# A change to a kernel

A Trainium2 kernel in raw Bass. Each change is traced through the code before it is run; then its result is given, and at the end why.

## The inputs

The reference program's inputs, by name, type and shape:

~~~text
x: float32 [32, 128, 128]
ctx_2048: float32 [32, 128, 256]
itok_Bx1_68_817: int32 [32, 1]
g_xattn: float32 [1]
g_ffn: float32 [1]
L0_xattn_b: float32 [128]
L0_ffn_wi: float32 [512, 128]
L0_ffn_bi: float32 [512]
L0_ffn_wo: float32 [128, 512]
L0_ffn_bo: float32 [128]
L0_ffn_lora_A: float32 [8, 16, 128]
L0_ffn_lora_B: float32 [8, 512, 16]
L0_ffn_gate_w: float32 [8, 128]
L0_ffn_gate_b: float32 [8]
~~~

## The kernel

This version passes the check below. Parts that the changes do not touch are left out, as marked.

~~~python
from contextlib import ExitStack
import concourse.bass as bass
from concourse import mybir
ALU = mybir.AluOpType
ACT = mybir.ActivationFunctionType
AX = mybir.AxisListType
F32 = mybir.dt.float32
F32R = mybir.dt.float32r
BF16 = mybir.dt.bfloat16
I32 = mybir.dt.int32
MASK = -1.0e12
EPS = 1.0e-5
QPART = [0, 0, 1, 1, 0, 2]
KPART = [0, 1, 0, 1, 2, 0]
STEP = 8
# ... lines 16 to 18 left out
def flamingo(nc, x, ctx, seq_len, g_xattn, g_ffn, b, wi, bi, wo, bo, lora_a, lora_b, gate_w, gate_b, out):
    B, S, D = x.shape
    H = 16
    DH = D // H
    F = wi.shape[0]
    E, R, _ = lora_a.shape
    FC = F // 128
    PAIRS = B // 2
    QUADS = B // 4
    SLOTS = 4
    HP = H // 2
    ROWS = 2 * DH
    CH = 4
    G = 4
    GT = 4
    GROUPS = B // GT
    UW = E * R + E
    LINES = 2
    NV = 4
    es = ExitStack()
    with es:
        def sb(name, shape, dt):
            return es.enter_context(nc.sbuf_tensor(name, shape, dt))
# ... lines 42 to 45 left out
        X = sb("X", [128, B, D], F32)
        KV = sb("KV", [128, B, 2 * D], F32)
        ident = sb("ident", [128, 128], F32)
        identb = sb("identb", [128, 128], BF16)
        zerosb = sb("zerosb", [ROWS, 512], BF16)
        half_neg = sb("half_neg", [128, B], F32)
# ... lines 52 to 88 left out
        gw_in = sb("gw_in", [E, D], F32)
        wiT = sb("wiT", [128, FC, 128], F32)
        woT = sb("woT", [128, FC, 128], F32)
        bT = sb("bT", [128, FC, 128], F32)
        wi_part = sb("wi_part", [128, 2, FC, 128], F32R)
        b_part = sb("b_part", [128, 2, FC, 128], F32R)
        agT = sb("agT", [128, UW], F32)
        bi_col = sb("bi_col", [128, FC], F32)
        nbi_col = sb("nbi_col", [128, FC], F32)
        bi_wide = sb("bi_wide", [128, FC, 128], F32)
        bo_rows = sb("bo_rows", [128, D], F32)
# ... lines 100 to 110 stand in the diff
        lexp = sb("lexp", [128, GT, E], F32)
        lsum = sb("lsum", [128, GT], F32)
        score = sb("score", [128, GT, E], F32)
        top = sb("top", [128, 2, GT], F32)
        tie = sb("tie", [128, GT, E], F32)
        key = sb("key", [128, GT], F32)
        hot = sb("hot", [128, 2, GT, E], F32)
        hot_diff = sb("hot_diff", [128, GT, E], F32)
        gate = sb("gate", [128, 2, GT], F32)
# ... lines 120 to 128 stand in the diff
        h1 = sb("h1", [128, FC, 512], F32)
        hsum = sb("hsum", [128, FC, 512], F32)
        res = sb("res", [128, 2, GT, D], F32)
        bank = [psum(f"bank{i}", [128, 512], F32) for i in range(7)]
        bank_max = psum("bank_max", [128, 1024], BF16)
        sc1 = bank[0:2]
        sc2 = bank[2:4]
        o_acc, qk_t, o_t = bank[4:7]
        bank_out = bank_max[:, :].bitcast(F32)
# ... lines 138 to 152 left out
        s_xadd = sem("s_xadd")
# ... lines 154 to 163 left out
        s_wT = sem("s_wT")
        s_wTc = sem("s_wTc")
# ... lines 166 to 187 left out
        s_mTc = sem("s_mTc")
        s_sc2 = sem("s_sc2")
        s_exp = sem("s_exp")
        s_vpad = sem("s_vpad")
        s_pv = sem("s_pv")
        s_oc = sem("s_oc")
        s_oT = sem("s_oT")
        s_norm = sem("s_norm")
        s_stat2 = sem("s_stat2")
        s_pow2 = sem("s_pow2")
        s_xh2 = sem("s_xh2")
        s_xT = sem("s_xT")
        s_xTc = sem("s_xTc")
        s_ug = sem("s_ug")
# ... lines 202 to 205 left out
        s_uTc = sem("s_uTc")
        s_w_lo = sem("s_w_lo")
        s_x_hi = sem("s_x_hi")
        s_x_lo = sem("s_x_lo")
# ... lines 210 to 214 left out
        s_o = sem("s_o")
        s_fin = sem("s_fin")
        s_gated = sem("s_gated")
        s_base = sem("s_base")
        s_out = [sem("s_out0"), sem("s_out1")]
# ... lines 220 to 230 stand in the diff
        ONES = 1.0 + 16256 / 8388608
        BN_AT = []
        for lo, hi in BATCHES[:4]:
            BN_AT += [2 * lo + k + 1 for k in range(hi - lo)]
# ... lines 235 to 252 left out
        def products(p, r):
            s, t, c0 = (p // 2) % SLOTS, (p // 2) % 2, 256 * (p % 2)
            dst = stack[r:r + STEP * (ROWS - 1) + 1:STEP, s, :, :].rearrange("p h (s c) -> p h s c", s=2)
            first, step = QPART[r], PARTS + KPART[r] - QPART[r]
            return dst[:, :, :, c0:c0 + 256], part[:, t, first:first + step + 1:step, c0:c0 + 256]
        def halves(t):
            return t.rearrange("p (s c) -> p s c", s=2)
        def v_window(n, c, g):
            at = (c * G + g) * 32
            return vpad[:, n % NV, at:at + 32]
        def v_column(u):
            return 2 * DH * (u % 2)
        def chunk_bank(i):
# ... lines 266 to 271 stand in the diff
        @block.sync
        def _(sp):
            ctx_t = ctx.rearrange("b s d -> s b d")
            x_t = x.rearrange("b s d -> s b d")
            def load_k(k):
                lo, hi = BATCHES[k]
                sp.dma_start(KV[:, lo:hi, 0:D], ctx_t[:, lo:hi, 0:D]).then_inc(s_kv[k], 16)
            def load_v(lo, hi):
                sp.dma_start(KV[:, lo:hi, D:2 * D], ctx_t[:, lo:hi, D:2 * D]).then_inc(s_v[0 if lo == 0 else 1], 16)
            def load_kv(k):
                lo, hi = BATCHES[k]
                sp.dma_start(KV[:, lo:hi, :], ctx_t[:, lo:hi, :]).then_inc(s_kv[k], 16)
            def load_x(k):
                lo, hi = BATCHES[k]
                sp.dma_start(X[:, lo:hi, :], x_t[:, lo:hi, :]).then_inc(s_x[k], 16)
            def rows(s, r, lo, hi):
                return stack[r:r + STEP * (ROWS - 1) + 1:STEP, s, :, lo:hi]
            def clear_max(Q):
                if Q >= SLOTS:
                    sp.wait_ge(s_sc2, 4 * CH * (Q - SLOTS + 1))
                else:
                    sp.wait_ge(s_ones[Q], FILLS[Q])
# ... lines 294 to 312 left out
            def load_weights(k):
                if k == 0:
                    sp.dma_start(wi_in[:, :, :], wi.rearrange("(c p) d -> p c d", p=128)).then_inc(s_w, 16)
                if k == 1:
                    sp.dma_start(wo_in[:, :], wo).then_inc(s_w, 16)
                if 2 <= k < 2 + FC:
                    c = k - 2
                    sp.dma_start(b_in[:, c, :, :],
                                 lora_b[:, c * 128:(c + 1) * 128, :].rearrange("e p r -> p e r")).then_inc(s_w, 16)
                if k == 6:
                    sp.dma_start(a_in[:, :], lora_a.rearrange("e r d -> (e r) d")).then_inc(s_w, 16)
                    sp.dma_start(gw_in[:, :], gate_w).then_inc(s_w, 16)
                if k == 7:
                    with nc.allow_non_contiguous_dma(reason="512 biases to columns, once"):
                        sp.dma_start(bi_col[:, :], bi.rearrange("(c p) -> p c", p=128)).then_inc(s_w, 16)
                    sp.dma_start(bo_rows[:, :], bo.rearrange("(o k) -> o k", o=1).to_broadcast([128, D])).then_inc(s_w, 16)
                    sp.dma_start(gb_rows[:, :], gate_b.rearrange("(o k) -> o k", o=1).to_broadcast([128, E])).then_inc(s_w, 16)
# ... lines 330 to 354 left out
            for q in range(PAIRS + 1):
# ... lines 356 to 360 left out
                if q + 3 < PAIRS:
# ... lines 362 to 365 left out
                if 0 <= q - 1 < PAIRS:
                    max_to_stack(q - 1)
# ... lines 368 to 380 stand in the diff
            pool.memset(zerosb[:, :].bitcast(F32), 0.0).then_inc(s_zeros, 1)
            pool.memset(slot_words(0)[:, 2048:4096], ONES).then_inc(s_ones[0], 1)
            pool.memset(ident[:, :], 0.0).then_inc(s_ident, 1)
            pool.wait_ge(s_ident, 1)
            pool.affine_select(out=ident[:, :], in_=ident[:, :], compare_op=ALU.not_equal, fill=1.0, base=0,
# ... lines 386 to 397 left out
            def bias_sum():
# ... lines 399 to 402 left out
                pool.tensor_scalar(mask_rows[:, :], key_id[:, :], seq_colf[:, 0:1], MASK, ALU.is_ge,
                                   ALU.mult).then_inc(s_bias, 1)
# ... lines 405 to 434 left out
            def normalise(p):
                pool.wait_ge(s_qmul, batch_of(2 * p) - 1)
                pool.wait_ge(s_qkT, p - 1)
                for i in range(2):
                    pool.tensor_scalar(xhat[:, p % 2, i, :].rearrange("p (a d h) -> p a d h", a=2, d=DH),
                                       X[:, 2 * p + i, :].rearrange("p (a h d) -> p a d h", a=2, d=DH),
                                       mv[:, 2 * p + i, 0:1], qmul[:, 2 * p + i:2 * p + i + 1],
                                       ALU.subtract, ALU.mult).then_inc(s_xhat, 1)
            def place_v(n):
# ... lines 444 to 452 left out
                dst = vpad[:, n % NV, :].rearrange("p (b c g w) -> p b g c w", b=2, c=2, g=G)
                for c in range(2):
                    pool.tensor_copy(dst[:, :, :, c, v_column(c):v_column(c) + DH], v[:, :, :, c, :]).then_inc(s_vpad, 1)
            def third_part(p):
# ... lines 457 to 459 left out
                pool.tensor_tensor(pair_part(2, p), halves(rest[:, p % 2, :]), pair_part(1, p),
                                   ALU.subtract).then_inc(s_t3, 1)
            def split_max(p):
                src = negmax[:, p % 2, :, :].rearrange("p i (a h) -> p i a h", a=2)
# ... lines 464 to 466 left out
                pool.wait_ge(s_max, 2 * CH * (p + 1))
# ... lines 468 to 471 left out
                pool.tensor_copy(parts[:, :, :, 0, :], src).then_inc(s_msplit, 1)
                pool.wait_ge(s_msplit, o + 1)
                pool.tensor_tensor(rest_of, src, parts[:, :, :, 0, :], ALU.subtract).then_inc(s_msplit, 1)
# ... lines 475 to 477 left out
                pool.tensor_tensor(parts[:, :, :, 2, :], rest_of, parts[:, :, :, 1, :],
                                   ALU.subtract).then_inc(s_msplit, 1)
# ... lines 480 to 491 stand in the diff
                if g == 0:
                    pool.wait_ge(s_shift, 3)
                else:
                    pool.wait_ge(s_fin, NFIN * g)
# ... lines 496 to 501 stand in the diff
            power(0)
            bias_sum()
# ... lines 504 to 509 left out
            normalise(2)
# ... lines 511 to 518 left out
            pool.iota(first[:, :], pattern=[[-1, E]], base=E, channel_multiplier=0,
                      allow_small_or_imprecise_dtypes=True).then_inc(s_first, 1)
            power(3)
            for q in range(PAIRS + 3):
                if 0 <= q - 1 < PAIRS:
                    split_max(q - 1)
                if q + 4 < PAIRS:
# ... lines 526 to 533 stand in the diff
                    place_v(2 * q - 3)
                if q + 4 < PAIRS:
# ... lines 536 to 558 stand in the diff
            act.dma_start(seq_row[:, :], seq_len.rearrange("b o -> o b").to_broadcast([128, B])).then_inc(s_seq, 16)
            act.dma_start(b_rows[:, :], b.rearrange("(o k) -> o k", o=1).to_broadcast([B, S])).then_inc(s_b, 16)
# ... lines 561 to 568 left out
            def copy_line(Q):
                act.wait_ge(s_lineT, Q + 1)
                act.activation(bias_line[:, 512 * Q:512 * Q + 512], bank[4 + 2 * Q][0:ROWS, :], ACT.Copy).then_inc(s_line, 1)
# ... lines 572 to 603 left out
            def copy_weights(i):
                dst = (wiT, woT, bT)[i][:, :, :].rearrange("p c f -> p (c f)") if i < 3 else agT[:, :]
                act.wait_ge(s_wT, i + 1)
                act.activation(dst, qk_t[:, 0:dst.shape[1]], ACT.Copy).then_inc(s_wTc, 1)
                if i in (0, 2):
                    hi = (wi_part, None, b_part)[i][:, 0, :, :].rearrange("p c f -> p (c f)")
                    act.activation(hi, qk_t[:, :], ACT.Copy).then_inc(s_wTc, 1)
            def first_part(p):
# ... lines 612 to 614 left out
                act.activation(pair_part(0, p), halves(transposed(p)[:, :]), ACT.Copy).then_inc(s_t1, 1)
            def second_part(p):
                act.wait_ge(s_rest, p + 1)
                act.activation(pair_part(1, p), halves(rest[:, p % 2, :]), ACT.Copy).then_inc(s_t2, 1)
            def exps(n, c):
# ... lines 620 to 623 left out
                act.activation(probs[:, i % 4, :], sc2[i % 2][:, :], ACT.Exp).then_inc(s_exp, 1)
            def copy_o(n):
                act.wait_ge(s_pv, CH * (n + 1))
                if n >= 4:
                    act.wait_ge(s_oT, n - 3)
                act.activation(o_rows[:, n % 4, :], o_acc[:, 256 * (n % 2):256 * (n % 2) + 256], ACT.Copy).then_inc(s_oc, 1)
            def copy_max(p):
                act.wait_ge(s_mT, p + 1)
# ... lines 632 to 665 stand in the diff
                if g >= 1:
                    act.wait_ge(s_hs, i - FC + 1)
                act.activation(h1[:, c, :], chunk_bank(i)[:, :], ACT.Relu,
                               bias=bi_col[:, c:c + 1]).then_inc(s_h1, 1)
# ... lines 670 to 688 left out
            for q in range(PAIRS + 3):
                for i in range(2):
                    n = 2 * q + i - LAG
                    for c in range(CH):
# ... lines 693 to 712 left out
                        if (q, i, c) == (1, 1, 2):
                            ones_in_slot(3, 3)
# ... lines 715 to 738 stand in the diff
                if g + 2 < GROUPS:
                    copy_xT(g + 2)
                relu(g, 1)
                if g + 1 < GROUPS:
# ... lines 743 to 750 stand in the diff
                    gate_exp(g + 2)
        @block.tensor
        def _(pe):
            pe.wait_ge(s_ident, 2)
            def transpose_weights(k):
                if k == 0:
# ... lines 757 to 770 stand in the diff
                               b_in[:, c, :, :].rearrange("p e r -> p (e r)"))[k]
                        mm = pe.transpose(qk_t[:, c * 128:(c + 1) * 128], src, ident[:, :])
                mm.then_inc(s_wT, 1)
# ... lines 774 to 781 left out
            def transpose_q(p):
# ... lines 783 to 786 left out
                for i in range(2):
                    mm = pe.transpose(transposed(p)[:, i * 128:(i + 1) * 128], xhat[:, p % 2, i, :], ident[:, :])
                mm.then_inc(s_qkT, 1)
            def place_bias(Q):
# ... lines 791 to 793 left out
                for j in range(4):
                    for i in range(PARTS):
                        mm = pe.matmul(bank[4 + 2 * Q][0:ROWS, j * 128:(j + 1) * 128],
# ... lines 797 to 828 left out
            def transpose_max(p):
# ... lines 830 to 834 left out
                for i in range(2):
                    mm = pe.transpose(bank_max[:, i * 128:(i + 1) * 128], max_part[:, p % 2, i, :], identb[:, :])
                mm.then_inc(s_mT, 1)
            def weigh_v(n, c):
                i = CH * n + c
                if c == 0:
                    pe.wait_ge(s_vpad, 2 * (n + 1))
                    if n == 0:
                        pe.wait_ge(s_line, LINES)
                    else:
                        pe.wait_ge(s_oc, n)
                pe.wait_ge(s_exp, i + 1)
                c0 = 256 * (n % 2) + 128 * (c // 2)
                for j in range(G):
                    mm = pe.matmul(o_acc[32 * j:32 * j + 32, c0:c0 + 128], v_window(n, UNITS2[c], j),
                                   probs[:, i % 4, j * 128:(j + 1) * 128], start=(c % 2 == 0),
                                   stop=(c % 2 == 1))
                mm.then_inc(s_pv, 1)
            def transpose_o(n):
                pe.wait_ge(s_oc, n + 1)
                if n >= 2 and n % 2 == 0:
                    pe.wait_ge(s_norm, NNORM * (n // 2))
                for i in range(2):
                    at = 256 * (n % 2) + 128 * i
                    mm = pe.transpose(o_t[:, at:at + 128], o_rows[:, n % 4, i * 128:(i + 1) * 128], ident[:, :])
                mm.then_inc(s_oT, 1)
            def transpose_x(g):
# ... lines 862 to 873 stand in the diff
                if g >= 1:
                    pe.wait_ge(s_u, 4 * g)
                else:
# ... lines 877 to 894 stand in the diff
                    mm.then_inc(s_uT, 1)
            def three(dst, w, v, start, stop, closed=False):
                for k, (a, b) in enumerate(((0, 0), (0, 1), (1, 0))):
                    mm = pe.matmul(dst, w[a], v[b], start=(start and k == 0), stop=(closed or (stop and k == 2)),
                                   skip_group_check=closed)
                return mm
            def first_expert(g, c):
# ... lines 902 to 908 stand in the diff
                if c == 0:
                    pe.wait_ge(s_u_lo, 2 * g + 1)
                three(chunk_bank(i)[:, :], [b_part[:, k, c, :] for k in range(2)],
                      [u_part[:, 0, k, :] for k in range(2)], False, True).then_inc(s_a, 1)
            def second_expert(g, c):
                i = FC * g + c
# ... lines 915 to 917 left out
                three(chunk_bank(i)[:, :], [b_part[:, k, c, :] for k in range(2)],
                      [u_part[:, 1, k, :] for k in range(2)], False, True, closed=True).then_inc(s_d, 1)
            def out_weights(g):
                pe.wait_ge(s_hs, FC * (g + 1))
                if g >= 1:
                    pe.wait_ge(s_fin, NFIN * g)
                for t in range(GT):
# ... lines 925 to 931 stand in the diff
            transpose_k(0)
            transpose_q(0)
# ... lines 934 to 939 left out
            for q in range(PAIRS + 3):
                for i in range(2):
                    m, n = 2 * q + i, 2 * q + i - LAG
                    for c in range(CH):
                        scores(m, n, c)
                        if (i, c) == (0, 1) and q + 3 < PAIRS:
# ... lines 946 to 949 left out
                        if c % 2 == 1:
                            behind(CH * n + c - 3)
# ... lines 952 to 974 stand in the diff
                first_expert(g, 3)
                second_expert(g, 2)
                if g + 1 < GROUPS:
                    transpose_u(g + 1)
                second_expert(g, 3)
                if g + 2 < GROUPS:
                    lora_and_gates(g + 2)
                out_weights(g)
        @block.vector
        def _(dve):
            def stats_of(n):
                dve.wait_ge(s_x[batch_of(n)], 16)
                dve.bn_stats(stats[:, n, :], X[:, n, :]).then_inc(s_stat, 1)
            def aggregate(n):
                dve.wait_ge(s_stat, BN_AT[n])
                dve.bn_aggr(mv[:, n, :], stats[:, n, :]).then_inc(s_stat, 1)
            def variances(k):
                lo, hi = BATCHES[k]
                dve.wait_ge(s_stat, 2 * hi)
                dve.tensor_scalar(veps[:, lo:hi], mv[:, lo:hi, 1], EPS, None, ALU.add).then_inc(s_var, 1)
            def scale(k):
                lo, hi = BATCHES[k]
# ... lines 997 to 1011 left out
            def normalise(p):
                dve.wait_ge(s_scale, p + 1)
                for i in range(2):
                    n = 2 * p + i
                    dve.tensor_scalar(xhat[:, p % 2, i, :].rearrange("p (a d h) -> p a d h", a=2, d=DH),
                                      X[:, n, :].rearrange("p (a h d) -> p a d h", a=2, d=DH),
                                      mv[:, n, 0:1], qmul[:, n:n + 1], ALU.subtract, ALU.mult).then_inc(s_xhat0, 1)
# ... lines 1019 to 1062 left out
            def add_attention(p, step):
                heads = o_t[:, :].rearrange("p (i u w) -> p i u w", i=2, w=2 * DH)
                if step == 0:
                    dve.wait_ge(s_oT, 2 * (p + 1))
                    dve.reciprocal(rsum[:, :], o_t[:, :].rearrange("p (u w) -> p u w", w=2 * DH)[:, :, DH]).then_inc(s_norm, 1)
                else:
                    if p == 0:
                        dve.wait_ge(s_tanh, 1)
                    dve.wait_ge(s_norm, NNORM * p + 1)
                    dve.scalar_tensor_tensor(
                        out=KV[:, 2 * p:2 * p + 2, 0:D].rearrange("p i (u d) -> p i u d", d=DH), in0=heads[:, :, :, 0:DH],
# ... lines 1074 to 1100 stand in the diff
            def gate_step(ins):
                steps[0] += 1
                ins.then_inc(s_gate, 1)
            def last_step():
                dve.wait_ge(s_gate, steps[0])
            def gates_shift(g):
                dve.wait_ge(s_ug, g + 1)
                if g == 0:
                    dve.wait_ge(s_first, 1)
                else:
                    last_step()
                for i in range(2):
                    src = ug_bank(2 * i)[:, 0:2 * UW].rearrange("p (t w) -> p t w", t=2)[:, :, E * R:UW]
                    gate_step(dve.tensor_tensor(lg[:, 2 * i:2 * i + 2, :], src,
                                                gb_rows[:, None, :].to_broadcast([128, 2, E]), ALU.add))
                last_step()
                gate_step(dve.tensor_reduce(lmax[:, :], lg[:, :, :], AX.X, ALU.max))
                last_step()
                if g >= 1:
                    dve.wait_ge(s_gexp, g)
                gate_step(dve.tensor_tensor(lsh[:, :, :], lg[:, :, :], wide(lmax), ALU.subtract))
            def gates_score(g):
                dve.wait_ge(s_gexp, g + 1)
                gate_step(dve.tensor_reduce(lsum[:, :], lexp[:, :, :], AX.X, ALU.add))
                last_step()
                gate_step(dve.reciprocal(lmax[:, :], lsum[:, :]))
                last_step()
                gate_step(dve.tensor_tensor(score[:, :, :], lexp[:, :, :], wide(lmax), ALU.mult))
            def gates_top(i):
                last_step()
                gate_step(dve.tensor_reduce(top[:, i, :], score[:, :, :], AX.X, ALU.max))
                last_step()
                gate_step(dve.tensor_tensor(tie[:, :, :], score[:, :, :], wide(top[:, i, :]), ALU.is_equal))
            def gates_pick(i):
                last_step()
                gate_step(dve.tensor_tensor(lg[:, :, :], tie[:, :, :],
                                            first[:, None, :].to_broadcast([128, GT, E]), ALU.mult))
                last_step()
                gate_step(dve.tensor_reduce(key[:, :], lg[:, :, :], AX.X, ALU.max))
                last_step()
                gate_step(dve.tensor_tensor(hot[:, i, :, :], lg[:, :, :], wide(key), ALU.is_equal))
            def gates_drop():
                last_step()
                gate_step(dve.scalar_tensor_tensor(
                    out=score[:, :, :].rearrange("p t e -> p (t e)"),
                    in0=hot[:, 0, :, :].rearrange("p t e -> p (t e)"), scalar=-2.0,
                    in1=score[:, :, :].rearrange("p t e -> p (t e)"), op0=ALU.mult, op1=ALU.add))
            def gates_end(g):
                gate_step(dve.tensor_tensor(lsum[:, :], top[:, 0, :], top[:, 1, :], ALU.add))
                last_step()
                gate_step(dve.tensor_tensor(hot_diff[:, :, :], hot[:, 1, :, :], hot[:, 0, :, :], ALU.subtract))
                if g >= 2:
                    dve.wait_ge(s_base, g - 1)
                gate_step(dve.tensor_scalar(gate[:, g % 2, :], lsum[:, :], tanh_g[:, 1:2], None, ALU.mult))
            def mask_u(g):
# ... lines 1156 to 1158 left out
                for k, m in enumerate((hot[:, 0, :, :], hot_diff[:, :, :])):
                    for i in range(2):
                        for_tiles = ug_bank(2 * i)[:, 0:2 * UW].rearrange("p (t w) -> p t w", t=2)[:, :, 0:E * R]
                        dve.tensor_tensor(u[:, k, 2 * i:2 * i + 2, :, :],
                                          for_tiles.rearrange("p t (e r) -> p t e r", e=E),
                                          m[:, 2 * i:2 * i + 2, :, None].to_broadcast([128, 2, E, R]),
                                          ALU.mult).then_inc(s_u, 1)
            def sum_experts(g, c):
                i = FC * g + c
                dve.wait_ge(s_d, i + 1)
# ... lines 1169 to 1187 stand in the diff
                    for c in range(CH):
                        if 0 <= m < B:
                            row_max(m, c)
                        if (i, c) == (0, 3) and q + 3 < PAIRS:
                            first_rest(q + 3)
                        if (i, c) in ((0, 0), (0, 1)) and 0 <= q - 4 < PAIRS:
# ... lines 1194 to 1202 left out
                        if q >= 1 and i == 1 and later < B and (q == 1 or c % 2 == 1):
                            stats_of(later)
# ... lines 1205 to 1266 stand in the diff
                    u_low(g + 1)
                if g + 2 < GROUPS:
                    gates_shift(g + 2)
                    gates_score(g + 2)
                    gates_top(0)
                    gates_pick(0)
                finish(g)
                if g + 2 < GROUPS:
                    gates_drop()
# ... lines 1276 to 1296 left out
~~~

## The check

Each version is built for the chip and then run in the instruction-level simulator with its race detector on. The run must end, and the outputs must be finite and agree with the reference within bounds. A version can fail by a data race, a semaphore race, a deadlock, NaN or inf, wrong values, a read of memory that it has not written, or a refusal by the build. The simulator fills memory that was never written with NaN and refuses most reads of bytes that still belong to an earlier tile.

## Change 1, to the kernel above

~~~diff
--- before.py
+++ after.py
@@ -100,11 +100,11 @@
         shift = sb("shift", [128, D], F32)
         gb_rows = sb("gb_rows", [128, E], F32)
         first = sb("first", [128, E], F32)
-        stats2 = sb("stats2", [128, GT, 6], F32)
-        mv2 = sb("mv2", [128, GT, 2], F32)
-        veps2 = sb("veps2", [128, GT], F32)
-        rstd2 = sb("rstd2", [128, GT], F32)
-        nmean2 = sb("nmean2", [128, GT], F32)
+        stats2 = sb("stats2", [128, B, 6], F32)
+        mv2 = sb("mv2", [128, B, 2], F32)
+        veps2 = sb("veps2", [128, B], F32)
+        rstd2 = sb("rstd2", [128, B], F32)
+        x_part = sb("x_part", [128, 2, 2, 512], F32R)
         lg = sb("lg", [128, GT, E], F32)
         lmax = sb("lmax", [128, GT], F32)
         lsh = sb("lsh", [128, GT, E], F32)
@@ -120,9 +120,6 @@
         lent = ExitStack()
         stack = lent.enter_context(nc.sbuf_tensor("stack", [128, SLOTS, HP, 1024], BF16))
         lent.close()
-        xhat2 = sb("xhat2", [128, GT, D], F32)
-        xT = sb("xT", [128, 2, 512], F32)
-        x_part = sb("x_part", [128, 2, 2, 512], F32R)
         u = sb("u", [128, 2, GT, E, R], F32)
         u_part = sb("u_part", [128, 2, 2, 512], F32R)
         base = sb("base", [128, GT, D], F32)
@@ -220,11 +217,11 @@
         LEAD = 2
         LAG = 5
         FILL = 1024
-        WEIGHTS_AT = PAIRS - 3
+        WEIGHTS_AT = 2 * PAIRS - 7
         BATCHES = [(0, 2), (2, 4), (4, 8), (8, 12)] + [(n, n + 4) for n in range(12, B, 4)]
         NNORM = 2
         NMS = 4
-        NST2 = 10
+        NST2 = 9
         NGATE = 21
         NFIN = GT
         FILLS = (2, 4, 4, 4)
@@ -266,6 +263,12 @@
             return bank[2 + i % 3]
         def ug_bank(t):
             return bank[t // 2]
+        def u_banks(g):
+            return (qk_t[:, :], bank_out) if g == 0 else (qk_t[:, :], o_t[:, :])
+        def spare(g):
+            return KV[:, GT * g:GT * (g + 1), D:2 * D]
+        def by_sample(t):
+            return t.rearrange("p (t d) -> p t d", t=GT)
         def bank_cols(t):
             return t[:, :].rearrange("p (j k) -> p j k", j=G)
         block = es.enter_context(nc.Block())
@@ -368,13 +371,17 @@
                 if q + 3 < PAIRS:
                     pair_to_stack(q + 3, 1)
                     pair_to_stack(q + 3, 2)
-                load_weights(q - 4)
-            for g in range(GROUPS):
-                sp.wait_ge(s_fin, NFIN * (g + 1))
-                sp.dma_start(out.rearrange("b s d -> s b d")[:, GT * g:GT * g + GT, :],
-                             res[:, g % 2, :, :]).then_inc(s_out[g % 2], 16)
+                load_weights(q - 2)
+            def store(g, lo, hi):
+                sp.wait_ge(s_fin, NFIN * g + hi)
+                sp.dma_start(out.rearrange("b s d -> s b d")[:, GT * g + lo:GT * g + hi, :],
+                             res[:, g % 2, lo:hi, :]).then_inc(s_out[g % 2], 16)
+            for g in range(GROUPS - 1):
+                store(g, 0, GT)
+            store(GROUPS - 1, 0, GT // 2)
+            store(GROUPS - 1, GT // 2, GT)
             sp.wait_ge(s_out[0], 16 * (GROUPS // 2))
-            sp.wait_ge(s_out[1], 16 * (GROUPS // 2))
+            sp.wait_ge(s_out[1], 16 * (GROUPS // 2 + 1))
         @block.gpsimd
         def _(pool):
             pool.memset(half_neg[:, :], -0.5).then_inc(s_half, 1)
@@ -480,12 +487,24 @@
             def weight_low(whole, parts, ready):
                 pool.wait_ge(s_wTc, ready)
                 pool.tensor_tensor(parts[:, 1, :, :], whole[:, :, :], parts[:, 0, :, :], ALU.subtract).then_inc(s_w_lo, 1)
+            def residual(g):
+                pool.wait_ge(s_norm, NNORM * 2 * (g + 1))
+                pool.tensor_tensor(X[:, GT * g:GT * (g + 1), :], X[:, GT * g:GT * (g + 1), :],
+                                   KV[:, GT * g:GT * (g + 1), 0:D], ALU.add).then_inc(s_xadd, 1)
             def rsqrt2(g):
-                pool.wait_ge(s_stat2, NST2 * g + 9)
-                pool.tensor_tensor(rstd2[:, :], veps2[:, :], half_neg[:, 0:GT], ALU.pow).then_inc(s_pow2, 1)
+                pool.wait_ge(s_stat2, NST2 * (g + 1))
+                pool.tensor_tensor(rstd2[:, GT * g:GT * (g + 1)], veps2[:, GT * g:GT * (g + 1)], half_neg[:, 0:GT],
+                                   ALU.pow).then_inc(s_pow2, 1)
+            def normalise2(g):
+                pool.wait_ge(s_pow2, g + 1)
+                pool.wait_ge(s_vpad, 2 * GT * (g + 1))
+                for t in range(GT):
+                    n = GT * g + t
+                    pool.tensor_scalar(spare(g)[:, t, :], X[:, n, :], mv2[:, n, 0:1], rstd2[:, n:n + 1],
+                                       ALU.subtract, ALU.mult).then_inc(s_xh2, 1)
             def x_low(g):
                 pool.wait_ge(s_x_hi, g + 1)
-                pool.tensor_tensor(x_part[:, g % 2, 1, :], xT[:, g % 2, :], x_part[:, g % 2, 0, :],
+                pool.tensor_tensor(by_sample(x_part[:, g % 2, 1, :]), spare(g), by_sample(x_part[:, g % 2, 0, :]),
                                    ALU.subtract).then_inc(s_x_lo, 1)
             def make_base(g):
                 pool.wait_ge(s_gate, NGATE * (g + 1))
@@ -496,6 +515,7 @@
                 pool.tensor_tensor(base[:, :, :], gate[:, g % 2, :, None].to_broadcast([128, GT, D]),
                                    shift[:, None, :].to_broadcast([128, GT, D]), ALU.mult).then_inc(s_gated, 1)
                 pool.wait_ge(s_gated, g + 1)
+                pool.wait_ge(s_xadd, g + 1)
                 pool.tensor_tensor(base[:, :, :], base[:, :, :], X[:, GT * g:GT * (g + 1), :],
                                    ALU.add).then_inc(s_base, 1)
             bias_places()
@@ -526,8 +546,6 @@
                     permute_k(q + 4)
                 if q >= 2 and q % 2 == 0 and q // 2 + 3 < len(BATCHES):
                     power(q // 2 + 3)
-                if q == PAIRS:
-                    rsqrt2(0)
                 if q == 2:
                     place_v(0)
                 if 2 <= q and 2 * q - 3 < B:
@@ -536,23 +554,42 @@
                     normalise(q + 4)
                 if 2 <= q and 2 * q - 2 < B:
                     place_v(2 * q - 2)
-                if q == PAIRS:
-                    rsqrt2(1)
                 if q + 3 < PAIRS:
                     third_part(q + 3)
-                if q == WEIGHTS_AT + 1:
+                if q == PAIRS - 4:
+                    residual(0)
+                if q == PAIRS - 3:
+                    residual(1)
                     weight_low(wiT, wi_part, 2)
-                if q == WEIGHTS_AT + 2:
+                if q == PAIRS - 2:
+                    rsqrt2(0)
+                    normalise2(0)
+                    residual(2)
+                if q == PAIRS - 1:
+                    rsqrt2(1)
+                    normalise2(1)
                     weight_low(bT, b_part, 5)
+                if q == PAIRS:
+                    x_low(0)
+                    residual(3)
+                    rsqrt2(2)
+                    normalise2(2)
                 if q == PAIRS + 1:
-                    rsqrt2(2)
-                    x_low(0)
+                    residual(4)
+                    residual(5)
+                    rsqrt2(3)
+                if q == PAIRS + 2:
+                    normalise2(3)
+                    residual(6)
             for g in range(GROUPS):
-                if g + 3 < GROUPS:
-                    rsqrt2(g + 3)
                 if g + 1 < GROUPS:
                     x_low(g + 1)
+                if g == 0:
+                    residual(7)
                 make_base(g)
+                if g + 4 < GROUPS:
+                    rsqrt2(g + 4)
+                    normalise2(g + 4)
         @block.scalar
         def _(act):
             act.dma_start(seq_col[:, :], seq_len).then_inc(s_col, 16)
@@ -632,34 +669,23 @@
                 if p >= 2:
                     act.wait_ge(s_maxrow[(p - 2) % 4], 16 * ((p - 2) // 4 + 1))
                 act.activation(max_rows[:, p % 2, :], bank_max[:, 0:256], ACT.Copy).then_inc(s_mTc, 1)
-            def normalise(g):
-                act.wait_ge(s_stat2, NST2 * (g + 1))
-                act.wait_ge(s_pow2, g + 1)
-                if g >= 1:
-                    act.wait_ge(s_xT, g)
-                for t in range(GT):
-                    act.activation(xhat2[:, t, :], X[:, GT * g + t, :], ACT.Identity, bias=nmean2[:, t:t + 1],
-                                   scale=rstd2[:, t:t + 1]).then_inc(s_xh2, 1)
             def copy_xT(g):
                 act.wait_ge(s_xT, g + 1)
-                if g >= 2:
-                    act.wait_ge(s_ug, g - 1)
-                    act.wait_ge(s_x_lo, g - 1)
-                act.activation(xT[:, g % 2, :], qk_t[:, :], ACT.Copy).then_inc(s_xTc, 1)
+                act.activation(spare(g), by_sample(qk_t[:, :]), ACT.Copy).then_inc(s_xTc, 1)
             def x_high(g):
                 act.wait_ge(s_xTc, g + 1)
                 if g >= 2:
                     act.wait_ge(s_d, FC * (g - 1))
-                act.activation(x_part[:, g % 2, 0, :], xT[:, g % 2, :], ACT.Copy).then_inc(s_x_hi, 1)
+                act.activation(by_sample(x_part[:, g % 2, 0, :]), spare(g), ACT.Copy).then_inc(s_x_hi, 1)
             def gate_exp(g):
                 act.wait_ge(s_gate, NGATE * g + 4)
                 act.activation(lexp[:, :, :], lsh[:, :, :], ACT.Exp).then_inc(s_gexp, 1)
             def copy_uT(g):
-                for i, src in enumerate((qk_t, o_t)):
+                for i, src in enumerate(u_banks(g)):
                     act.wait_ge(s_uT, 2 * g + i + 1)
                     if g >= 1:
                         act.wait_ge(s_d, FC * g)
-                    act.activation(u_part[:, i, 0, :], src[:, :], ACT.Copy).then_inc(s_uTc, 1)
+                    act.activation(u_part[:, i, 0, :], src, ACT.Copy).then_inc(s_uTc, 1)
             def relu(g, c):
                 i = FC * g + c
                 act.wait_ge(s_a, i + 1)
@@ -715,24 +741,19 @@
                         if (q, i, c) == (1, 1, 3):
                             act.wait_ge(s_gates, 32)
                             act.activation(tanh_g[:, :], gates[:, :], ACT.Tanh).then_inc(s_tanh, 1)
-                        if c == 3 and 0 <= 2 * (q - WEIGHTS_AT) + i < 4:
-                            copy_weights(2 * (q - WEIGHTS_AT) + i)
+                        if c == 3 and 0 <= 2 * q + i - WEIGHTS_AT < 4:
+                            copy_weights(2 * q + i - WEIGHTS_AT)
                         at = (q - PAIRS, i, c)
-                        if at == (0, 0, 3):
-                            normalise(0)
-                        if at == (0, 1, 2):
+                        if at == (-1, 0, 3):
                             copy_xT(0)
-                        if at == (1, 0, 0):
+                        if at == (-1, 1, 1):
+                            x_high(0)
+                        if at == (0, 1, 0):
+                            copy_xT(1)
+                        if at == (0, 1, 1):
                             gate_exp(0)
-                        if at == (1, 0, 1):
-                            normalise(1)
-                        if at == (1, 1, 1):
-                            copy_xT(1)
-                        if at == (1, 1, 2):
-                            x_high(0)
-                        if at == (2, 0, 1):
-                            normalise(2)
-            copy_uT(0)
+                        if at == (1, 1, 3):
+                            copy_uT(0)
             gate_exp(1)
             for g in range(GROUPS):
                 relu(g, 0)
@@ -743,8 +764,6 @@
                     x_high(g + 1)
                 relu(g, 2)
                 relu(g, 3)
-                if g + 3 < GROUPS:
-                    normalise(g + 3)
                 if g + 1 < GROUPS:
                     copy_uT(g + 1)
                 if g + 2 < GROUPS:
@@ -757,14 +776,14 @@
                     pe.wait_ge(s_w, 16 * 11)
                     pe.wait_ge(s_rest, PAIRS)
                 else:
-                    pe.wait_ge(s_wTc, (2, 3, 5, 6)[k - 1])
+                    pe.wait_ge(s_wTc, (2, 3, 5)[k - 1])
                 if k == 3:
                     pe.transpose(qk_t[:, 0:128], a_in[:, :], ident[:, :])
-                    mm = pe.transpose(qk_t[:, 128:UW], gw_in[:, :], ident[0:E, 0:E])
-                elif k == 4:
+                    pe.transpose(qk_t[:, 128:UW], gw_in[:, :], ident[0:E, 0:E])
                     pe.wait_ge(s_shift, 2)
                     for c in range(FC):
-                        mm = pe.matmul(qk_t[:, 0:D], bi_wide[:, c, :], woT[:, c, :], start=(c == 0), stop=(c == FC - 1))
+                        mm = pe.matmul(qk_t[:, 256:256 + D], bi_wide[:, c, :], woT[:, c, :], start=(c == 0),
+                                       stop=(c == FC - 1))
                 else:
                     for c in range(FC):
                         src = (wi_in[:, c, :], wo_in[:, c * 128:(c + 1) * 128],
@@ -862,12 +881,13 @@
                 pe.wait_ge(s_xh2, GT * (g + 1))
                 if g == 0:
                     pe.wait_ge(s_shift, 3)
+                    pe.wait_ge(s_wTc, 6)
                 elif g == 1:
                     pe.wait_ge(s_xTc, 1)
                 elif g >= 2:
                     pe.wait_ge(s_u_lo, 2 * g - 3)
                 for t in range(GT):
-                    mm = pe.transpose(qk_t[:, t * 128:(t + 1) * 128], xhat2[:, t, :], ident[:, :])
+                    mm = pe.transpose(qk_t[:, t * 128:(t + 1) * 128], spare(g)[:, t, :], ident[:, :])
                 mm.then_inc(s_xT, 1)
             def lora_and_gates(g):
                 pe.wait_ge(s_xTc, g + 1)
@@ -877,18 +897,20 @@
                     pe.wait_ge(s_max, CH * B)
                 for t in range(GT):
                     c0 = (t % 2) * UW
-                    mm = pe.matmul(ug_bank(t)[:, c0:c0 + UW], xT[:, g % 2, t * 128:(t + 1) * 128], agT[:, :],
+                    mm = pe.matmul(ug_bank(t)[:, c0:c0 + UW], spare(g)[:, t, :], agT[:, :],
                                    start=True, stop=True)
                 mm.then_inc(s_ug, 1)
             def transpose_u(g):
-                for i, dst in enumerate((qk_t, o_t)):
+                for i, dst in enumerate(u_banks(g)):
                     pe.wait_ge(s_u, 4 * g + 2 * (i + 1))
                     if i == 0:
                         pe.wait_ge(s_xTc, min(g + 2, GROUPS))
-                    elif g >= 1:
+                    elif g == 0:
+                        pe.wait_ge(s_mTc, PAIRS)
+                    elif g == 1:
+                        pe.wait_ge(s_norm, NNORM * PAIRS)
+                    else:
                         pe.wait_ge(s_u_lo, 2 * g)
-                    else:
-                        pe.wait_ge(s_norm, NNORM * PAIRS)
                     for t in range(GT):
                         mm = pe.transpose(dst[:, t * 128:(t + 1) * 128],
                                           u[:, i, t, :, :].rearrange("p e r -> p (e r)"), ident[:, :])
@@ -902,7 +924,11 @@
                 i = FC * g + c
                 if c == 0:
                     pe.wait_ge(s_x_lo, g + 1)
-                if i >= 3:
+                if i < 2:
+                    pe.wait_ge(s_exp, CH * B - 1 + i)
+                elif i == 2:
+                    pe.wait_ge(s_oc, B)
+                else:
                     pe.wait_ge(s_hs, i - 2)
                 three(chunk_bank(i)[:, :], [wi_part[:, k, c, :] for k in range(2)],
                       [x_part[:, g % 2, k, :] for k in range(2)], True, False)
@@ -925,7 +951,7 @@
                     for c in range(FC):
                         mm = pe.matmul(bank_out[:, t * 128:(t + 1) * 128], hsum[:, c, t * 128:(t + 1) * 128], woT[:, c, :],
                                        start=(c == 0), stop=(c == FC - 1))
-                mm.then_inc(s_o, 1)
+                    mm.then_inc(s_o, 1)
             def behind(j):
                 if 0 <= j < CH * B:
                     weigh_v(j // CH, j % CH)
@@ -952,23 +978,31 @@
                             behind(CH * n + c - 2)
                         if i == 0 and c == 2 and 0 <= q - 1 < PAIRS:
                             transpose_max(q - 1)
-                        if c == 2 and 0 <= 2 * (q - WEIGHTS_AT) + i < 5:
-                            transpose_weights(2 * (q - WEIGHTS_AT) + i)
+                        if c == 2 and 0 <= 2 * q + i - WEIGHTS_AT < 4:
+                            transpose_weights(2 * q + i - WEIGHTS_AT)
                         at = (q - PAIRS, i, c)
-                        if at == (0, 1, 1):
+                        if at == (-1, 0, 1):
                             transpose_x(0)
-                        if at == (0, 1, 3):
+                        if at == (0, 0, 1):
                             lora_and_gates(0)
-                        if at == (1, 1, 0):
+                        if at == (0, 0, 2):
                             transpose_x(1)
-            transpose_u(0)
-            lora_and_gates(1)
-            pe.wait_ge(s_w_lo, 2)
+                        if at == (1, 1, 1):
+                            transpose_u(0)
+                        if at == (1, 1, 2):
+                            lora_and_gates(1)
+                        if at == (2, 1, 0):
+                            pe.wait_ge(s_w_lo, 2)
+                            first_expert(0, 0)
+                        if at == (2, 1, 2):
+                            first_expert(0, 1)
             for g in range(GROUPS):
-                first_expert(g, 0)
+                if g >= 1:
+                    first_expert(g, 0)
                 if g + 2 < GROUPS:
                     transpose_x(g + 2)
-                first_expert(g, 1)
+                if g >= 1:
+                    first_expert(g, 1)
                 second_expert(g, 0)
                 first_expert(g, 2)
                 second_expert(g, 1)
@@ -1074,27 +1108,22 @@
                         scalar=tanh_g[:, 0:1],
                         in1=rsum[:, :].rearrange("p (i u) -> p i u", i=2)[:, :, :, None].to_broadcast([128, 2, H, DH]),
                         op0=ALU.mult, op1=ALU.mult).then_inc(s_norm, 1)
-            def residual(g):
-                dve.wait_ge(s_norm, NNORM * 2 * (g + 1))
-                dve.tensor_tensor(X[:, GT * g:GT * (g + 1), :], X[:, GT * g:GT * (g + 1), :],
-                                  KV[:, GT * g:GT * (g + 1), 0:D], ALU.add).then_inc(s_xadd, 1)
-            def stats2_of(g):
+            def stats2_of(g, k):
                 o = NST2 * g
-                residual(g)
-                if g >= 1:
-                    dve.wait_ge(s_xh2, GT * g)
-                dve.wait_ge(s_xadd, g + 1)
-                for t in range(GT):
-                    dve.bn_stats(stats2[:, t, :], X[:, GT * g + t, :]).then_inc(s_stat2, 1)
-                for t in range(GT):
-                    dve.wait_ge(s_stat2, o + t + 1)
-                    dve.bn_aggr(mv2[:, t, :], stats2[:, t, :]).then_inc(s_stat2, 1)
-                dve.wait_ge(s_stat2, o + 8)
-                dve.tensor_scalar(veps2[:, :], mv2[:, :, 1], EPS, None, ALU.add).then_inc(s_stat2, 1)
-            def shifts2(g):
-                dve.wait_ge(s_pow2, g + 1)
-                dve.scalar_tensor_tensor(out=nmean2[:, :], in0=mv2[:, :, 0], scalar=-1.0, in1=rstd2[:, :],
-                                         op0=ALU.mult, op1=ALU.mult).then_inc(s_stat2, 1)
+                if k == 0:
+                    dve.wait_ge(s_xadd, g + 1)
+                if k < 2:
+                    for t in range(2 * k, 2 * k + 2):
+                        n = GT * g + t
+                        dve.bn_stats(stats2[:, n, :], X[:, n, :]).then_inc(s_stat2, 1)
+                else:
+                    for t in range(GT):
+                        n = GT * g + t
+                        dve.wait_ge(s_stat2, o + t + 1)
+                        dve.bn_aggr(mv2[:, n, :], stats2[:, n, :]).then_inc(s_stat2, 1)
+                    dve.wait_ge(s_stat2, o + 2 * GT)
+                    dve.tensor_scalar(veps2[:, GT * g:GT * (g + 1)], mv2[:, GT * g:GT * (g + 1), 1], EPS, None,
+                                      ALU.add).then_inc(s_stat2, 1)
             def wide(t):
                 return t[:, :, None].to_broadcast([128, GT, E])
             steps = [0]
@@ -1169,19 +1198,28 @@
                 dve.scalar_tensor_tensor(out=hsum[:, c, :], in0=chunk_bank(i)[:, :], scalar=nbi_col[:, c:c + 1],
                                          in1=h1[:, c, :], op0=ALU.max, op1=ALU.add).then_inc(s_hs, 1)
             def u_low(g):
-                for k, src in enumerate((qk_t, o_t)):
+                for k, src in enumerate(u_banks(g)):
                     dve.wait_ge(s_uTc, 2 * g + k + 1)
-                    dve.tensor_tensor(u_part[:, k, 1, :], src[:, :], u_part[:, k, 0, :],
+                    dve.tensor_tensor(u_part[:, k, 1, :], src, u_part[:, k, 0, :],
                                       ALU.subtract).then_inc(s_u_lo, 1)
             def finish(g):
                 dve.wait_ge(s_base, g + 1)
                 if g >= 2:
                     dve.wait_ge(s_out[g % 2], 16 * (g // 2))
-                dve.wait_ge(s_o, g + 1)
                 for t in range(GT):
+                    dve.wait_ge(s_o, GT * g + t + 1)
                     dve.scalar_tensor_tensor(out=res[:, g % 2, t, :], in0=bank_out[:, t * 128:(t + 1) * 128],
                                              scalar=gate[:, g % 2, t:t + 1], in1=base[:, t, :], op0=ALU.mult,
                                              op1=ALU.add).then_inc(s_fin, 1)
+            def gates_of(g):
+                gates_shift(g)
+                gates_score(g)
+                gates_top(0)
+                gates_pick(0)
+                gates_drop()
+                gates_top(1)
+                gates_pick(1)
+                gates_end(g)
             for q in range(PAIRS + 4):
                 for i in range(2):
                     m, n = 2 * q + i, 2 * q + i - LAG
@@ -1205,62 +1243,58 @@
                             aggregate(later)
                             if later % 4 == 3:
                                 variances(later // 4 + 1)
+                        for g in range(GROUPS - 2):
+                            if q == PAIRS - 3 + g and (i, c) in ((0, 3), (1, 1), (1, 3)) and g < 3:
+                                stats2_of(g, i + c // 3 if i else 0)
                         at = (q - PAIRS, i, c)
-                        if at == (0, 0, 0):
-                            stats2_of(0)
-                        if at == (0, 0, 1):
-                            shifts2(0)
+                        if at == (0, 0, 3):
+                            gates_shift(0)
                         if at == (0, 1, 0):
-                            stats2_of(1)
-                        if at == (0, 1, 3):
-                            shifts2(1)
-                        if at == (1, 0, 0):
-                            gates_shift(0)
-                        if at == (1, 0, 1):
+                            for k in range(3):
+                                stats2_of(3, k)
+                        if at == (0, 1, 1):
                             gates_score(0)
                             gates_top(0)
-                        if at == (1, 0, 2):
+                        if at == (0, 1, 2):
                             gates_pick(0)
                             gates_drop()
                             gates_top(1)
-                        if at == (1, 0, 3):
+                        if at == (0, 1, 3):
                             gates_pick(1)
                             gates_end(0)
-                        if at == (1, 1, 0):
+                        if at == (1, 0, 1):
                             mask_u(0)
+                        if at == (1, 0, 3):
+                            for k in range(3):
+                                stats2_of(4, k)
                         if at == (1, 1, 1):
-                            stats2_of(2)
-                        if at == (1, 1, 2):
-                            shifts2(2)
-                        if (q, i, c) == (WEIGHTS_AT, 0, 3):
+                            for k in range(3):
+                                stats2_of(5, k)
+                        if at == (2, 0, 2):
+                            u_low(0)
+                        if at == (2, 0, 3):
+                            for k in range(3):
+                                stats2_of(6, k)
+                        if at == (2, 1, 0):
+                            gates_of(1)
+                        if (q, i, c) == (PAIRS - 4, 1, 2):
                             dve.wait_ge(s_w, 16 * 11)
                             dve.tensor_scalar(nbi_col[:, :], bi_col[:, :], -1.0, None, ALU.mult).then_inc(s_shift, 1)
                             dve.tensor_copy(bi_wide[:, :, :],
                                             bi_col[:, :, None].to_broadcast([128, FC, 128])).then_inc(s_shift, 1)
-                        if (q, i, c) == (WEIGHTS_AT + 2, 1, 0):
-                            dve.wait_ge(s_wT, 5)
-                            dve.scalar_tensor_tensor(out=shift[:, :], in0=bo_rows[:, :], scalar=2.0, in1=qk_t[:, 0:D],
+                        if (q, i, c) == (PAIRS - 2, 1, 0):
+                            dve.wait_ge(s_wT, 4)
+                            dve.wait_ge(s_wTc, 6)
+                            dve.scalar_tensor_tensor(out=shift[:, :], in0=bo_rows[:, :], scalar=2.0, in1=qk_t[:, 256:256 + D],
                                                      op0=ALU.mult, op1=ALU.add).then_inc(s_shift, 1)
-            def gates_of(g):
-                gates_shift(g)
-                gates_score(g)
-                gates_top(0)
-                gates_pick(0)
-                gates_drop()
-                gates_top(1)
-                gates_pick(1)
-                gates_end(g)
-            u_low(0)
-            gates_of(1)
             for g in range(GROUPS):
                 if g + 1 < GROUPS:
                     mask_u(g + 1)
                 sum_experts(g, 0)
-                if g + 3 < GROUPS:
-                    stats2_of(g + 3)
                 sum_experts(g, 1)
-                if g + 3 < GROUPS:
-                    shifts2(g + 3)
+                if g == 0:
+                    for k in range(3):
+                        stats2_of(GROUPS - 1, k)
                 sum_experts(g, 2)
                 sum_experts(g, 3)
                 if g + 1 < GROUPS:
~~~

### Trace

1. Hunks, in diff order.
- `stats2`, `mv2`, `veps2`, `rstd2` grow to B columns; `nmean2` goes; `x_part` moves above `stack`.
- `xhat2`, `xT` go, so `u`, `u_part`, `base`, `h1`, `hsum`, `res` start lower after `lent.close()`.
- `WEIGHTS_AT = 2 * PAIRS - 7`, `NST2 = 9`.
- New `u_banks` (`bank_out` for g = 0), `spare` (V half of `KV`), `by_sample`.
- Sync: weights load earlier; last store split; final `s_out[1]` count.
- Pool: `residual`, `normalise2`, `rsqrt2`, `x_low`, `make_base`; `s_xadd`, `s_xh2`, `s_vpad`; new schedule.
- Act: `normalise` removed; `copy_xT` loses two waits; new schedule.
- PE: bias matmul joins k = 3 at `qk_t[:, 256:256 + D]`; new waits in `transpose_x`, `transpose_u`, `first_expert`; `s_o` per tile; new schedule.
- DVE: `stats2_of(g, k)`, `u_low`, `finish` waits `s_o` per tile; new schedule.

2. Sizes. `residual(7)` points to GROUPS = 8, so B = 32, PAIRS = 16, WEIGHTS_AT = 25, with D = 128, FC = 4. SBUF grows by 8 KiB for `x_part` and about 1 KiB of statistics. The total cannot be formed, since allocation lines are left out.

3. Weights. Do the counts still meet? `s_w` gets 1 + 1 + 4 + 2 + 3 = 11 DMAs, the last at q = 9. `2 * q + i - 25` gives k = 0 at (12, 1), k = 1 at (13, 0), k = 2 at (13, 1), k = 3 at (14, 0). k = 0 waits `s_rest` 16, and `first_rest(15)` is issued at q = 12, (0, 3). k = 3 waits `s_shift` 2, given at DVE (12, 1, 2). `s_wTc` runs 2, 3, 5, 6 and `s_wT` ends at 4. The DVE read of `qk_t[:, 256:256 + D]` waits `s_wT` 4 and `s_wTc` 6, so ScalarE has left the bank first. `start=True` clears written-bits and not data, so the transposed `agT` columns survive. `transpose_x(0)` waits `s_shift` 3 and `s_wTc` 6 before reusing the bank.

4. Second norm. `i + c // 3 if i else 0` gives k = 0, 1, 2 at (0, 3), (1, 1), (1, 3). Each group increments `s_stat2` 4 + 4 + 1 = 9 times, matching `NST2`. DVE runs groups 0 to 2 at q = 13 to 15, group 3 at q = 16, groups 4 and 5 at q = 17, group 6 at q = 18, and group 7 in the final loop. Pool waits 9, 18, 27 at q = 14, 15, 16, each one q behind its producer. `residual(g)` waits `s_norm` 4(g + 1): `residual(0)` at q = 12 needs 4, and `residual(6)` at q = 18 needs 28, which `add_attention(13)` gives at DVE q = 17 if the left-out call passes q − 4 as its guard suggests. `residual(7)` follows `x_low(1)`, which needs `x_high(1)` after `relu(0, 1)`; none of that needs `stats2_of(7, ·)`. No cycle appears.

5. `spare(g)`. Is V overwritten while still needed? `pool.wait_ge(s_vpad, 2 * GT * (g + 1))` means both `place_v` copies of every sample in the group have completed. The chain that follows is `s_xh2` 4(g + 1), then `transpose_x`, then `s_xT`, then `copy_xT` overwriting `spare(g)`, then `s_xTc`. `lora_and_gates` and `x_high` wait `s_xTc`, and `x_low` waits `s_x_hi`. The two waits removed from `copy_xT` guarded a two-slot `xT`; each group now has its own bytes. `transpose_x(6)` needs `s_xh2` 28, and `normalise2(6)` runs at pool g = 2, well before PE g = 4.

6. Stack reuse. A slot is 8 × 1024 × 2 = 16 KiB. If the freed space is reused from its start, `u` (4 KiB) and `u_part` (8 KiB) lie in slot 0, last used by quad 4 (samples 16 to 19). `mask_u(0)` at q = 17 follows `gates_shift(0)`, which waits `s_ug` 1 from a matmul issued at q = 16, when n is already 27. Matmuls complete in program order on TensorE, so those slot reads are finished. `mask_u`'s own waits are left out.

7. `bank_out` as a transpose target. `transpose_u(0)` waits `s_mTc` 16, the last `copy_max`. Then `s_uT` 2, `s_uTc` 2 and `u_low(0)` take the bank in turn. `out_weights(0)` waits `s_hs` 4, which comes from DVE instructions that complete after `u_low(0)` was run. For g = 1, `o_t` waits `s_norm` 32, the end of attention.

8. Early `first_expert`. i = 0 writes `bank[2]`, which is `sc2[0]`, last read by exp 126, the 127th increment: `CH * B - 1 + 0` = 127. i = 1 writes `bank[3]` and waits 128. i = 2 writes `bank[4]`, which is `o_acc`, and waits `s_oc` 32. All three match their last readers.

9. Stores. `finish(7)` waits `s_out[1]` 48, the stores of groups 1, 3, 5, with only one in flight at a time. Group 7 adds two stores, giving 80 = 16 × (4 + 1). No intermediate value is waited on while those two overlap.

10. `out_weights` against `finish`. `mm.then_inc(s_o, 1)` now sits inside the t loop, and `finish` has `dve.wait_ge(s_o, GT * g + t + 1)`. `bank_out` is `bank_max` as 512 fp32 columns, 2 KiB per partition, one bank; tile t is columns 128t to 128t + 127 on all 128 partitions. For g = 0, t = 0, DVE is released at `s_o` 1 and reads columns 0 to 127. PE goes on to t = 1, 2, 3 and writes columns 128 to 511 with no wait inside the loop. The only `s_fin` wait is `NFIN * g`, before the loop. Is the read of tile 0 ordered with the writes of tiles 1 to 3? It waits only for tile 0's matmuls. `s_base` 1 comes from Pool, which waits `s_gate`, `s_shift` and `s_xadd`, all earlier than `out_weights(0)`. The DVE work ahead of `finish(0)`, namely `u_low(1)` and `gates_shift(2)`, depends on `transpose_u(1)` and `lora_and_gates(2)`, which PE issues before `out_weights(0)`. So no semaphore separates them. The Trainium skill, "PSUM — Partial Sum Buffer", states that a TensorE write and a VectorE read on one bank and quadrant collide even at disjoint columns, and that PSUM must be guarded by bank. The old wait, `s_o` g + 1, came after all sixteen matmuls. The same gap recurs for t = 1 and t = 2 and in every group; at g = 7 no gate work delays DVE, so `finish(7)` starts as soon as `s_o` reaches 29. This is an unordered pair on one PSUM bank.

11. Weighing. Steps 3 to 9 close on printed waits, and no deadlock or unwritten read was found. Space stays open, though the growth is about 9 KiB. The missing order in step 10 holds on every schedule and is first met at `finish(0)`. The version should build, run through attention, and then be stopped by the race detector for a bank conflict between the `out_weights` matmuls and the DVE read of `bank_out`.

Verdict before the run: it fails with a data race (chance of passing: 10 in 100).

### Result

The version failed with a data race.

~~~text
PsumBankConflict: PSUM bank conflict (core 0): DVE READ(bank_max) and the earlier PE WRITE(bank_max) both use PSUM bank 7, partitions 0-31, and nothing orders them: the earlier instruction is PE instruction #1830 and engine DVE is only synchronized with PE instructions through #1818.
Prior Instruction I-4267 :  PE Matmult out=[dt.float32@bank_max_set+384:[[512, 128], [1, 128]]] in=[dt.float32@woT_set+384:[[512, 128], [1, 128]], dt.float32@hsum_set+1920:[[2048, 128], [1, 128]]] start_tensor_calc=False stop_tensor_calc=True tile_size=(128, 128) tile_position=(0, 0)  update:S[s_o]++1
Current Instruction I-5667 : DVE TensorScalarPtr wait:S[s_o]>=1 out=[dt.float32@res_set:[[1024, 128], [1, 128]]] in=[dt.float32@bank_max_set:[[512, 128], [1, 128]], dt.float32@gate_set:[[8, 128], [1, 1]], dt.float32@base_set:[[512, 128], [1, 128]]] op0=AluOpType.mult reverse0=False op1=AluOpType.add reverse1=False apply_transpose=False is_tensor_scalar_addr=False is_scalar_tensor_tensor=True is_tensor_tensor_scan=False negate_second_output=False  update:S[s_fin]++1
~~~

## Trying a fix

Step 10 found this fault. PE #1830, the matmul at `bank_max_set+384`, is tile 3, c = 3 of `out_weights(0)`; #1818, twelve matmuls earlier, ends tile 0. DVE waits only `S[s_o]>=1`. A repair must hold `finish` until all four tiles have left bank 7.

~~~diff
--- before.py
+++ after.py
@@ -1207,6 +1207,6 @@
                 if g >= 2:
                     dve.wait_ge(s_out[g % 2], 16 * (g // 2))
+                dve.wait_ge(s_o, GT * (g + 1))
                 for t in range(GT):
-                    dve.wait_ge(s_o, GT * g + t + 1)
                     dve.scalar_tensor_tensor(out=res[:, g % 2, t, :], in0=bank_out[:, t * 128:(t + 1) * 128],
                                              scalar=gate[:, g % 2, t:t + 1], in1=base[:, t, :], op0=ALU.mult,
~~~

The count 4(g + 1) is reached only after group g's sixteen matmuls, and the next `out_weights` waits `s_fin` 4(g + 1), so both directions on bank 7 are ordered. Per-tile increments and split stores remain. No deadlock follows, since those matmuls need only `s_hs` and earlier `s_fin`. Space is unchanged. The message came at `finish(0)`, so a fault in later groups may still be hidden; the printed waits for them appear to close. Chance of passing: 86 in 100.

The patched version passed the check.

The run confirms that waiting for `s_o` 4(g + 1) orders bank 7 in every group, and that no later fault was hidden from the check; it was not run on a chip. The patch cures the fault. The try says that a repair must hold `finish` for all four tiles, which is too strict: the matmuls of each later tile could instead wait for the read of the tile before it, or the tiles could go to different banks. The patch gives up the overlap of `finish` on one tile with the matmuls of later tiles, in the last group too. The per-tile increments remain, but `finish` no longer uses their intermediate counts.

## Why change 1 failed

The deciding rule is in the Trainium skill, "PSUM — Partial Sum Buffer": a TensorE write and a VectorE read of one bank and quadrant collide even at disjoint columns. Before the change, the single increment after all sixteen matmuls protected these lines. A chip would be harmed when the two overlap: that page reports a collision error and mostly wrong read data (not run).

The trace in hindsight. The forecast was right, and by the real cause; step 10 decided it. Step 2 inferred B = 32 from `residual(7)`. Step 4 rested on the left-out `add_attention` call, step 6 on a guessed reuse address and left-out `mask_u` waits, and step 3 on the left-out `transpose_q` and `first_rest` waits. The result settles the space doubt: the version built. The patched version differs only in the `s_o` wait of `finish`, so the check found nothing against what steps 3 to 9 cover. The trace named no second fault, and none showed.

To carry over. When a semaphore increment on matmuls is moved inward so that a reader starts per tile, check whether the later tiles are written into the same PSUM bank and 32-partition quadrant. Disjoint columns do not separate them. Each later write there must be ordered with the read, either by a reader that waits for it or by a write that waits for the read, or the tiles must lie in different banks or quadrants.
